# A change to a kernel

A Trainium2 kernel in raw Bass. Each change is traced through the code before it is run; then its result is given, and at the end why.

## The inputs

From the reference program:

~~~python
kernel_name = 'mk_gnn_preln_d4_gnn_r8_87c4cf'
~~~

The reference program's inputs, by name, type and shape:

~~~text
x: float32 [6250, 128]
src: int32 [206250]
dst: int32 [206250]
edge_attr_128: float32 [206250, 128]
edge_attr_2: float32 [206250, 2]
edge_weight: float32 [206250]
L1_gnn_mW1: float32 [258, 128]
L1_gnn_mb1: float32 [128]
L1_gnn_mW2: float32 [128, 128]
L1_gnn_mb2: float32 [128]
L1_gnn_uW1: float32 [256, 128]
L1_gnn_ub1: float32 [128]
L1_gnn_uW2: float32 [128, 128]
L1_gnn_ub2: float32 [128]
L1_gnn_gamma: float32 [128]
L1_gnn_beta: float32 [128]
L2_gnn_weight: float32 [128, 128]
L2_gnn_bias: float32 [128]
L3_gnn_W1: float32 [3, 128, 128]
L3_gnn_b1: float32 [3, 128]
L3_gnn_g1: float32 [3, 128]
L3_gnn_be1: float32 [3, 128]
L3_gnn_W2: float32 [3, 128, 128]
L3_gnn_b2: float32 [3, 128]
L3_gnn_g2: float32 [3, 128]
L3_gnn_be2: float32 [3, 128]
~~~

## The kernel

This version passes the check below. Parts that the changes do not touch are left out, as marked.

~~~python
from contextlib import ExitStack
import concourse.bass as bass
from concourse import mybir
FP32 = mybir.dt.float32
I32 = mybir.dt.int32
ALU = mybir.AluOpType
ACT = mybir.ActivationFunctionType
ENG = mybir.EngineType
NODES = 6250
EDGES = 206250
F = 128
P = 128
BLOCKS = -(-NODES // P)
LAST = NODES - (BLOCKS - 1) * P
TILES = -(-EDGES // P)
TAIL = EDGES - (TILES - 1) * P
SG = -(-(TILES + BLOCKS - 1) // P)
TROWS = SG * P
STEPS = TROWS
U = 16
QUAD = 4
QUADS = U // QUAD
AHEAD = 2 * QUAD
BODIES = STEPS // U
SLOTS = 8
PARTS = 3
KA = 2 * PARTS * PARTS
STAGED = 1 + 4 * BODIES
EPS = 1e-5
FAR = 1 << 20
LAYERS = 3
CHUNK = 4
CHUNKS = BLOCKS // CHUNK
C1 = CHUNKS + 1
WN = 2
WCOLS = WN * BLOCKS
WPB = P // WN
WINDOWS = BLOCKS * WPB
WG = -(-WINDOWS // P)
# ... lines 40 to 43 left out
HOTS = WPB // HW
HSLOTS = 2
# ... lines 46 to 55 stand in the diff
        def sb(name, shape, dt=FP32):
# ... lines 57 to 66 stand in the diff
        step_tab = nc.dram_tensor("step_tab", (2, AHEAD + TROWS), I32).ap()
        body_tab = nc.dram_tensor("body_tab", (2, BODIES + 1, 32), I32).ap()
        blk_row, start_row = body_tab[0], body_tab[1]
        rel_tab = nc.dram_tensor("rel_tab", (1, TROWS * P), BF16).ap()
        at_tab = nc.dram_tensor("at_tab", (TROWS, KA, P), BF16).ap()
        tables = [nc.dram_tensor(f"table{k}", (NODES, F), FP32).ap() for k in range(2)]
        X = sb("X", [P, BLOCKS, F])
        H = sb("H", [P, BLOCKS, F])
        ACC = sb("ACC", [P, BLOCKS, 2 * F + 1])
        T1 = sb("T1", [P, BLOCKS, F])
        BIG = sb("BIG", [P, 2 * NP])
        HT = BIG[:, 0:NP]
        T2 = BIG[:, NP:2 * NP]
# ... lines 80 to 88 left out
        G = G_.rearrange("p (s f) -> p s f", f=F)
        HE = HE_.rearrange("p (s f) -> p s f", f=2 * F + 1)
        DT = DT_.rearrange("p (s f) -> p s f", f=QUAD * P)
        D = [D_[:, k * P:(k + 1) * P] for k in range(U)]
# ... lines 93 to 96 left out
        REL = REL_WT[:, 0:TROWS]
        WT = REL_WT[:, TROWS:2 * TROWS]
        IDX = sb("IDX", [P, QUADS, QUAD], I32)
        T1f = T1[:, :, :].rearrange("p b f -> p (b f)")
        ACCf = ACC[:, :, :].rearrange("p b f -> p (b f)")
# ... lines 102 to 116 stand in the diff
        OR_, at = of_big(at, HSLOTS * HW * WPAD // 2)
        WST_, at = of_big(at, 2 * (2 + PARTS) * WPB * 2)
        assert at <= 2 * NP - WINDOWS
        OW_ = T1f[:, WINDOWS:WINDOWS + HSLOTS * PARTS * HW * WPAD // 2]
# ... lines 121 to 131 stand in the diff
        HP = BIG[:, 0:3 * NP // 2].bitcast(BF16).rearrange("p (b k f) -> p b k f", k=3, f=F)
        CIN = [BIG[:, 3 * NP // 2:2 * NP].bitcast(BF16), REL_WT[:, 0:NP // 2].bitcast(BF16)]
        NB_O, NB_OT, NB_Z, NB_ZT, NB_Y, NB_S = ([ACC[:, 2 * k + par, 0:F] for par in range(2)] for k in range(6))
        ident = sb("ident", [P, P])
        iota = sb("iota", [P, P])
        iotai = T1[:, 1, :].bitcast(I32)
        ones = sb("ones", [P, P])
# ... lines 139 to 154 left out
        g1c = sb("g1c", [P, 1])
        be1c = sb("be1c", [P, 1])
# ... lines 157 to 170 stand in the diff
        dlast = sb("dlast", [P, SG])
        svec = sb("svec", [P, SG])
        sveci = sb("sveci", [P, SG], I32)
        bs = sb("bs", [P, SG])
        b128 = sb("b128", [P, SG])
        ts = sb("ts", [P, SG])
        es = sb("es", [P, SG])
        tsi = sb("tsi", [P, SG], I32)
# ... lines 179 to 202 stand in the diff
        turned, turn_copied = sem("step_rows_turned"), sem("step_table_copied")
        table_out = sem("gather_table_stored")
# ... lines 205 to 207 left out
        relh_ready, rel_out = sem("rel_rows_halved"), sem("rel_table_stored")
        at_gathered, at_high, at_rest, at_out = sem("attr2_rows_gathered"), sem("attr2_part_ready"), sem("attr2_rest_ready"), sem("attr2_table_stored")
# ... lines 210 to 224 left out
        y_stats, y_aggr, y_std, y_rstd = sem("y_stats_ready"), sem("y_mean_var_ready"), sem("y_std_ready"), sem("y_rstd_ready")
        zn_ready, zT_ps, zT_sb = sem("z_normed"), sem("zT_in_psum"), sem("zT_in_sbuf")
# ... lines 227 to 236 stand in the diff
        group_ps, group_out, count_out = sem("group_in_psum"), sem("group_weights_copied"), sem("group_counts_copied")
        mat_out = [sem(f"matrix_block_stored{k}") for k in range(2)]
# ... lines 239 to 316 left out
        def two_ways(eng, overfull, dense, general):
            with eng.If(overfull == 0):
                dense()
            with eng.Else():
# ... lines 321 to 354 stand in the diff
                           (Wgs[:, :], W2g), (bc["mb1"][:, :], mb1.partition_broadcast(P)), (bc["mb2"][:, :], mb2.partition_broadcast(P)),
                           (bc["ub2"][:, :], ub2.partition_broadcast(P)), (bc["gamma"][:, :], gamma.partition_broadcast(P)),
                           (bc["beta"][:, :], beta.partition_broadcast(P)), (bc["bias2g"][:, :], bias2g.partition_broadcast(P)),
                           (ub1c[:, :], ub1.rearrange("(f a) -> f a", a=1))):
# ... lines 359 to 364 stand in the diff
            sp.dma_start(step_tab[1, AHEAD:].rearrange("(g p) -> p g", p=P), esi[:, :], allow_slow_non_contiguous=True).then_inc(step_rows_out, 16)
            sp.wait_ge(step_rows_out, 48)
            for k in range(2):
# ... lines 368 to 376 stand in the diff
            sp.dma_start(flag_tab, flag[:, :]).then_inc(flag_out, 16)
            overfull = flag_of(ENG.SP, sp)
# ... lines 379 to 420 left out
            with sp.Fori(0, LAYERS) as l:
                wait_alone(sp, layer_used, l)
                wait_alone(sp, gelu_done, l * BLOCKS)
                for to, of in ((lw1[:, :], L3W1T[bass.ds(l * F, F), :]), (lw2[:, :], L3W2T[bass.ds(l * F, F), :]),
# ... lines 425 to 428 left out
                    sp.dma_start(to, of).then_inc(layer_in, 16)
                sp.wait_ge(slots_free, STEPS + U)
                sp.wait_ge(h_ready, 4 * C1)
                two_ways(sp, overfull, lambda: load_counts(l), lambda: general_table(H, gelu_done, l * BLOCKS))
            sp.wait_ge(out_ready, 1)
            node_store(sp, out, X, out_stored)
# ... lines 435 to 441 stand in the diff
            pool.memset(ident[:, :], 0.0).then_inc(ident_zero, 1)
            pool.wait_ge(ident_zero, 1)
            pool.affine_select(out=ident[:, :], in_=ident[:, :], compare_op=ALU.not_equal, fill=1.0, base=0,
                               pattern=[[-1, P]], channel_multiplier=1).then_inc(consts, 1)
# ... lines 446 to 465 stand in the diff
            def staged_block(b, par, i):
                at = bass.ds(b * WPB, WPB)
# ... lines 468 to 490 left out
            def gathers(table, at, staged, slots, done):
                stage(0, 0, staged)
                with pool.Fori(0, BODIES) as i:
                    for q in range(QUADS):
                        stage(i * U + (q + 1) * QUAD, (q + 1) % QUADS, staged)
                        pool.wait_ge(staged, at * STAGED + (i * 4 + q + 1))
                        wait_alone(pool, slots, at * STEPS + (i * U + (q + 1) * QUAD))
# ... lines 498 to 503 left out
                wait_alone(pool, general_out, (at + 1) * 32)
                gathers(tables[0], at, general_staged, general_slots, general_gathered)
# ... lines 506 to 519 stand in the diff
                        wait_alone(pool, staged, i * QUADS + q + 1)
                        for u in range(QUAD):
                            pool.indirect_dma_start(G[:, q * QUAD + u, :], None, tables[1],
                                                    bass.IndirectOffsetOnAxis(ap=IDX[:, q, u:u + 1], axis=0)).then_inc(gathered[q], 16)
            pool.wait_ge(table_out, 32)
            pool.sem_inc(idx_free, 1)
            edge_gathers()
            wait_alone(pool, staged, BODIES * QUADS)
# ... lines 528 to 531 left out
        def _(act):
# ... lines 533 to 538 left out
            def relu_norm(n):
                act.wait_ge(norm_ready, n)
                def body(c, nb, par):
                    for j in range(nb):
                        b = c * CHUNK + j
                        last = act.activation(H[:, b, :], X[:, b, :], ACT.Relu, bias=nmr[:, bass.ds(b, 1)], scale=rstd[:, bass.ds(b, 1)])
                    last.then_inc(h_ready, 1)
                chunks(act, body)
            def copy_out(ready, done, to, pair, func=ACT.Copy, base=0, as_blocks=False, **kw):
                def body(c, nb, par):
                    act.wait_ge(ready, base + c + 1)
                    if as_blocks:
                        act.activation(blk(to, c, nb), bank3(pair, par, nb), func, **kw).then_inc(done, 1)
                    else:
                        act.activation(cols(to, c, nb), bank(pair, par, nb), func, **kw).then_inc(done, 1)
                chunks(act, body)
            act.wait_ge(consts, 5)
            stds(1)
            relu_norm(1)
            for k in range(3 * SG):
# ... lines 559 to 564 stand in the diff
                act.activation((LO, CODE, WW)[which][:, k // 3 * 4 * P:k // 3 * 4 * P + n], PS[k % 4][:, 0:n], ACT.Copy).then_inc(wcopied, 1)
            act.sem_inc(group_out, 4)
            act.sem_inc(count_out, 2)
            act.sem_inc(wsum_used, 2)
            def group_copies(b, par, i):
                act.wait_ge(mat_out[par], i * 32)
                act.wait_ge(wsum_ps, b + 1)
                for q in range(GROUPS):
                    act.wait_ge(group_ps, b * GROUPS + q + 1 + RING)
                    for pair, to, done in ((q % 2, CB[par], count_out), (4 + q % 4, WB[par], group_out)):
                        act.activation(
                            to.rearrange("p (h d) -> p h d", d=P)[:, :, q * QW * WN:(q + 1) * QW * WN].rearrange("p h (w j) -> p h w j", j=WN),
                            PS[pair][:, 0:QW * WCOLS].rearrange("p (w h j) -> p h w j", w=QW, j=WN), ACT.Copy).then_inc(done, 1)
            def copied_blocks():
                block_pairs(act, group_copies)
                act.wait_ge(mat_out[0], 32 * 25)
                act.wait_ge(mat_out[1], 32 * 24)
# ... lines 582 to 597 stand in the diff
            copy_out(p_ps, p_sb, T2n, 2, as_blocks=True)
            act.wait_ge(table_out, 32)
            def stage(col, q):
                act.activation(IDX[:, q, :], SRC[:, bass.ds(col, QUAD)], ACT.Copy).then_inc(staged, 1)
            def load_quad(step, q):
                act.dma_start(RELB[:, q, :], rel_tab[:, bass.ds(step * P, QUAD * P)].broadcast_to([P, QUAD * P])).then_inc(relb_in[q], 16)
                act.dma_start(A18[0:KA, q, :].rearrange("k (u e) -> k u e", e=P),
                              at_tab[bass.ds(step, QUAD), :, :].rearrange("u k e -> k u e")).then_inc(a18_in[q], 16)
# ... lines 606 to 646 left out
            with act.Fori(0, LAYERS) as l:
# ... lines 648 to 667 left out
                two_ways(act, overfull, lambda: parts(l), lambda: act.sem_inc(waits_passed, 1))
                wait_alone(act, layer_in, l * 128 + 128)
                staggered(act, ((1, turned_sum), (3, gelu_z), (2, std_z), (4, std_y), (4, layer_out)))
# ... lines 671 to 677 stand in the diff
            mm.then_inc(tau_ready, 1)
            for k in range(3 * SG):
# ... lines 680 to 696 stand in the diff
            def windows(b, par, products):
                for q in range(GROUPS):
# ... lines 699 to 702 left out
                    for j in range(QW):
# ... lines 704 to 706 left out
                        for k in range(PARTS):
                            mm = pe.matmul(PS[4 + q % 4][:, j * WCOLS:(j + 1) * WCOLS], one, OW[:, g % HSLOTS, k, w, 0:WCOLS],
# ... lines 709 to 711 left out
            def block_products(b, par):
                lead, share = 2, 7
                def some(q):
# ... lines 715 to 717 left out
                    if q >= lead:
                        for h in range((q - lead) * share // 2, (q - lead + 1) * share // 2):
                            mm = pe.matmul(PS[2 + par][:, 0:F], WB[par][:, h * P:(h + 1) * P], H[:, h, :], start=(h == 0), stop=(h == BLOCKS - 1))
# ... lines 721 to 724 left out
            def built_blocks():
# ... lines 726 to 729 left out
                last = block_products(BLOCKS - 1, 0)
# ... lines 731 to 733 left out
            def weight_products(base, array):
                def body(b, par, i):
                    pe.wait_ge(wblk_in[par], (i + 1) * 16)
                    pe.wait_ge(wsum_used, base * BLOCKS + b + 1)
                    for h in range(BLOCKS):
                        mm = pe.matmul(PS[par][:, 0:F], WIN[par][:, h * P:(h + 1) * P], array[:, h, :], start=(h == 0), stop=(h == BLOCKS - 1))
# ... lines 740 to 747 left out
            def turn(ready, offset, ps, sb_, array, pair, base=0):
                def body(c, nb, par):
                    pe.wait_ge(ready, c + offset)
                    pe.wait_ge(sb_, base + c)
                    for j in range(nb):
                        mm = pe.transpose(PS[pair + par][:, j * P:(j + 1) * P], array[:, c * CHUNK + j, :], ident[:, :])
                    mm.then_inc(ps, 1)
                chunks_of_pe(body)
            def times(ready, offset, ps, sb_, arrayT, weights, pair, base=0, bias=None):
                def body(c, nb, par):
                    pe.wait_ge(ready, c + offset)
                    pe.wait_ge(sb_, base + c)
                    for j in range(nb):
                        to = PS[pair + par][:, j * P:(j + 1) * P]
# ... lines 762 to 863 left out
        def _(dve):
            links = [0]
            def link(ins):
                ins.then_inc(link_done, 1)
                links[0] += 1
                dve.wait_ge(link_done, links[0])
# ... lines 870 to 888 left out
            def rstds(n):
# ... lines 890 to 892 left out
                dve.scalar_tensor_tensor(nmr[:, :], MV[:, :, 0], -1.0, rstd[:, :], ALU.mult, ALU.mult).then_inc(norm_ready, 1)
            dve.memset(wc[:, :], 0.0).then_inc(a18_clear, 1)
            link(dve.memset(X[:, BLOCKS - 1, :], 0.0))
            dve.sem_inc(acc_ready, 1)
            dve.wait_ge(consts, 5)
# ... lines 898 to 911 stand in the diff
            link(dve.scalar_tensor_tensor(thr[:, :], iota[:, 0:BLOCKS - 1], 1.0, PS[7][:, 0:BLOCKS - 1], ALU.add, ALU.add))
            for g in range(SG):
                last = dve.tensor_scalar(cmp[:, g, :], thr[:, :], svec[:, g:g + 1], None, ALU.is_le, ALU.add, accum_out=bs[:, g:g + 1])
# ... lines 915 to 919 left out
            link(dve.tensor_copy(tsi[:, :], b128[:, :]))
            dve.tensor_scalar(b128[:, :], bs[:, :], float(P), None, ALU.mult)
# ... lines 922 to 941 stand in the diff
                link(dve.tensor_scalar(wmask[:, PARTS:PARTS + 1], svec[:, 0:1], float((j + 1) * 2 * PARTS), None, ALU.is_lt))
                link(dve.tensor_tensor(wmask[:, j:j + 1], wmask[:, j:j + 1], wmask[:, PARTS:PARTS + 1], ALU.mult))
            for j in range(PARTS):
                link(dve.tensor_copy(wpart[j][:, :], wc[:, :]))
                link(dve.tensor_tensor(wc[:, :], wc[:, :], wpart[j][:, :], ALU.subtract))
# ... lines 947 to 978 stand in the diff
            def along(par, k, g, n):
                return WST[:, par, k, g * HW:(g + 1) * HW, :].rearrange("p w (a j) -> p w a j", a=1).broadcast_to([P, HW, n // 4, 4])
            def four(to):
                return to.rearrange("p w (c j) -> p w c j", j=4)
            def added(b, par):
                dve.wait_ge(wsum_ps, b + 3)
                dve.tensor_tensor(X[:, b, :], X[:, b, :], PS[2 + par][:, 0:F], ALU.add).then_inc(wsum_used, 1)
            def onehots(b, par, late):
                wait_alone(dve, ws_ready, b + 1)
                for g in range(HOTS):
                    k = g % HSLOTS
# ... lines 990 to 996 stand in the diff
                        last = dve.tensor_tensor(four(OW[:, k, part, :, :]), four(OR[:, k, 0, :, :]), along(par, 2 + part, g, WPAD), ALU.mult)
                    last.then_inc(hot_ready, 1)
# ... lines 999 to 1047 left out
            def q_out(c, nb, par):
                dve.wait_ge(p_ps, c + 1)
                for j in range(nb):
                    last = dve.tensor_tensor(T1[:, c * CHUNK + j, :], PS[4 + par][:, j * P:(j + 1) * P], bc["mb1"][:, :], ALU.add)
# ... lines 1052 to 1059 left out
            def dve_quad(i, q, b, on):
                def step_onehot(u):
                    if on(0):
                        last = dve.tensor_scalar(D[q * QUAD + u], iota[:, :], REL[:, bass.ds(i * U + q * QUAD + u, 1)], None, ALU.is_equal)
# ... lines 1064 to 1099 left out
                    last = dve.scalar_tensor_tensor(ACC[:, b, 0:F], bc["mb2"][:, :], cn[:, bass.ds(b, 1)], PS[2 + par][:, j * P:(j + 1) * P], ALU.mult, ALU.add)
# ... lines 1101 to 1104 left out
                dve.tensor_tensor(blk(H, c, nb), blk(H, c, nb), wide("ub2", nb), ALU.add).then_inc(s_ready, 1)
# ... lines 1106 to 1159 left out
            with dve.Fori(0, LAYERS) as l:
# ... lines 1161 to 1221 left out
                dve.sem_inc(layer_used, 1)
            dve.wait_ge(gelu_done, LAYERS * BLOCKS)
            def final(c, nb, par):
                dve.tensor_tensor(blk(X, c, nb), blk(X, c, nb), blk(H, c, nb), ALU.add).then_inc(s_ready, 1)
# ... lines 1226 to 1232 stand in the diff
    import numpy as np
    import concourse.bacc as bacc
    from concourse.bass_utils import run_bass_kernel_spmd
    nc = bacc.Bacc("TRN2", target_bir_lowering=False, num_devices=1)
    layout = {"L3_gnn_W1": lambda a: a.transpose(0, 2, 1).reshape(LAYERS * F, F),
# ... lines 1238 to 1246 stand in the diff
    out = nc.dram_tensor("out", (NODES, F), FP32, kind="ExternalOutput").ap()
    build_gnn(nc, *args, out)
    r = run_bass_kernel_spmd(nc, [arrays], core_ids=[0])
    return r.results[0]["out"]
~~~

## The check

Each version is built for the chip and then run in the instruction-level simulator with its race detector on. The run must end, and the outputs must be finite and agree with the reference within bounds. A version can fail by a data race, a semaphore race, a deadlock, NaN or inf, wrong values, a read of memory that it has not written, or a refusal by the build. The simulator fills memory that was never written with NaN and refuses most reads of bytes that still belong to an earlier tile.

## Change 1, to the kernel above

~~~diff
--- before.py
+++ after.py
@@ -46,10 +46,15 @@
 WPAD = 4 * -(-WCOLS // 4)
 BF16 = mybir.dt.bfloat16
 NP = BLOCKS * P
-RUN = P + 1
+HALF = P // WN
+RUN = HALF + 1
+SUP = 2 * P
+SUPS = TROWS * P // SUP
+WCH = 5
+WGC = WG // WCH
 SPECIAL = TROWS
-assert BODIES * U == STEPS and CHUNKS * CHUNK + 1 == BLOCKS and CHUNKS % 2 == 0 and TROWS >= TILES
-def build_gnn(nc, x, src, dst, weight, attr128, attr2, mW1, mb1, mW2, mb2, uW1, ub1, uW2, ub2, gamma, beta,
+assert WCH * WGC == WG and BODIES * U == STEPS and CHUNKS * CHUNK + 1 == BLOCKS and CHUNKS % 2 == 0 and TROWS >= TILES
+def build_gnn(nc, x, rec, dst_rows, ends, sup_ends, attr128, attr2, mW1, mb1, mW2, mb2, uW1, ub1, uW2, ub2, gamma, beta,
               W2g, bias2g, L3W1T, L3b1, L3g1, L3be1, L3W2T, L3b2, L3g2, L3be2, out):
     ctx = ExitStack()
     with ctx:
@@ -57,10 +62,6 @@
             return ctx.enter_context(nc.sbuf_tensor(name, shape, dt))
         def sem(name):
             return ctx.enter_context(nc.semaphore(name))
-        src_rows = nc.dram_tensor("src_rows", (TROWS + 1, P), I32).ap()
-        dst_rows = nc.dram_tensor("dst_rows", (TROWS + 1, P), I32).ap()
-        w_rows = nc.dram_tensor("w_rows", (TROWS + 1, P), FP32).ap()
-        dlast_tab = nc.dram_tensor("dlast_tab", (1, TROWS), FP32).ap()
         flag_tab = nc.dram_tensor("flag_tab", (1, 1), I32).ap()
         weight_mat = nc.dram_tensor("weight_mat", (BLOCKS, P, NP), FP32).ap()
         count_mat = nc.dram_tensor("count_mat", (BLOCKS, P, NP), BF16).ap()
@@ -102,15 +103,14 @@
         LO = T1f[:, 0:WINDOWS // 2].bitcast(BF16)
         CODE = T1f[:, WINDOWS // 2:WINDOWS].bitcast(BF16)
         WW = BIG[:, 2 * NP - WINDOWS:2 * NP]
-        SR = ACCf[:, 0:WG * P].bitcast(I32)
-        DR = ACCf[:, WG * P:WG * (P + RUN)].bitcast(I32)
-        WR = ACCf[:, WG * (P + RUN):WG * (2 * P + RUN)]
-        LOF = BIG[:, 0:WG * P]
-        CODEF = BIG[:, WG * P:2 * WG * P]
-        DLB = BIG[:, 0:TROWS]
-        TJ = BIG[:, TROWS:2 * TROWS]
-        TD = BIG[:, 2 * WG * P:3 * WG * P].bitcast(I32)
-        TDF = BIG[:, WG * P:2 * WG * P]
+        TD = ACCf[:, 0:WG * SUP]
+        RB = ACCf[:, 0:WG * WN * RUN * 3].rearrange("p (g j c r) -> p g j c r", j=WN, c=RUN, r=3)
+        TJ = BIG[:, 0:WGC * SUPS].rearrange("p (k c) -> p k c", c=SUPS)
+        DLBI = BIG[:, WGC * SUPS:(WGC + 1) * SUPS].bitcast(I32)
+        DLB = BIG[:, (WGC + 1) * SUPS:(WGC + 2) * SUPS]
+        LOF = BIG[:, 0:WG * P].rearrange("p (g j c) -> p g j c", j=WN, c=HALF)
+        CODEF = BIG[:, WG * P:2 * WG * P].rearrange("p (g j c) -> p g j c", j=WN, c=HALF)
+        WF = T1f[:, NP - WG * P:NP].rearrange("p (g j c) -> p g j c", j=WN, c=HALF)
         def hots(flat, slots, c):
             return flat.bitcast(BF16).rearrange("p (s k w c) -> p s k w c", s=HSLOTS, k=slots, w=HW)
         OA_, at = of_big(NP, HSLOTS * HW * P // 2)
@@ -121,11 +121,11 @@
         assert WINDOWS + HSLOTS * PARTS * HW * WPAD // 2 <= NP
         OA, OR, OW = hots(OA_, 1, P), hots(OR_, 1, WPAD), hots(OW_, PARTS, WPAD)
         WST = WST_.bitcast(BF16).rearrange("p (a k w j) -> p a k w j", a=2, k=2 + PARTS, w=WPB)
-        RELH0 = WG * (2 * P + RUN)
+        RELH0 = WG * WN * RUN * 3
         RELH = ACCf[:, RELH0:RELH0 + TROWS // 2].bitcast(BF16).rearrange("p (g c) -> p g c", c=P)
-        AT = ACCf[:, 0:SG * 2 * P]
+        AT = T1f[:, NP - SG * 2 * P:NP]
         ATv = AT.rearrange("p (g e c) -> p g e c", e=P, c=2)
-        PT = ACCf[:, SG * 2 * P:SG * 2 * P + SG * PARTS * P].bitcast(BF16).rearrange("p (g k e) -> p g k e", k=2 * PARTS, e=P)
+        PT = BIG[:, 2 * NP - SG * PARTS * P:2 * NP].bitcast(BF16).rearrange("p (g k e) -> p g k e", k=2 * PARTS, e=P)
         WB = [ACCf[:, k * NP:(k + 1) * NP] for k in range(2)]
         CB = [HT.bitcast(BF16)[:, k * NP:(k + 1) * NP] for k in range(2)]
         WIN = [BIG[:, k * NP:(k + 1) * NP] for k in range(2)]
@@ -157,14 +157,16 @@
         b1r = sb("b1r", [1, F])
         b2r = sb("b2r", [1, F])
         w2i = sb("w2i", [P, WG], I32)
-        w2 = sb("w2", [P, WG])
+        wnode = sb("wnode", [P, WN, WG])
         tw = sb("tw", [P, WG])
         twi = sb("twi", [P, WG], I32)
-        wstart = sb("wstart", [P, WG], I32)
+        wstart = sb("wstart", [P, WN, WG], I32)
+        held = sb("held", [P, WN, WG])
         over = sb("over", [P, WG])
         flag = sb("flag", [1, 1], I32)
         WS = sb("WS", [P, 2, WPB])
         iotab = sb("iotab", [P, P], BF16)
+        iotab1 = sb("iotab1", [P, P], BF16)
         thr = sb("thr", [P, BLOCKS - 1])
         thrb = sb("thrb", [P, BLOCKS - 1])
         dlasti = sb("dlasti", [P, SG], I32)
@@ -179,24 +181,21 @@
         bsi = sb("bsi", [P, SG], I32)
         esi = sb("esi", [P, SG], I32)
         es2i = sb("es2i", [P, SG], I32)
-        fill = T1[:, 0, :].bitcast(I32)
         ST = sb("ST", [P, BLOCKS, 6])
         MV = sb("MV", [P, BLOCKS, 2])
         rstd = sb("rstd", [P, BLOCKS])
         nmr = sb("nmr", [P, BLOCKS])
         rcnt = sb("rcnt", [P, BLOCKS])
         cn = sb("cn", [P, BLOCKS])
-        RS = HT[:, 0:SG * P].bitcast(I32).rearrange("p (g c) -> p g c", c=P)
-        RD = HT[:, SG * P:2 * SG * P].bitcast(I32).rearrange("p (g c) -> p g c", c=P)
-        RW = HT[:, 2 * SG * P:3 * SG * P].rearrange("p (g c) -> p g c", c=P)
-        RELF = T2[:, 0:SG * P].rearrange("p (g c) -> p g c", c=P)
+        RS = BIG[:, 2 * NP - SG * 3 * P:2 * NP].rearrange("p (g c r) -> p g c r", c=P, r=3)
+        RELF = BIG[:, 0:SG * P].rearrange("p (g c) -> p g c", c=P)
+        SRCF = BIG[:, SG * P:2 * SG * P].rearrange("p (g c) -> p g c", c=P)
         cmp = T2[:, 2 * SG * P:2 * SG * P + SG * (BLOCKS - 1)].rearrange("p (g b) -> p g b", b=BLOCKS - 1)
-        SRCF = T2[:, SG * P:2 * SG * P].rearrange("p (g c) -> p g c", c=P)
         PS = [ctx.enter_context(nc.psum_tensor(f"ps{k}", [P, 512], FP32)) for k in range(8)]
         waits_passed = sem("waits_passed")
         fill_ready, consts, ident_zero = sem("fill_ready"), sem("consts"), sem("ident_zero")
         x_in, weights_in, layer_in = sem("x_in"), sem("weights_in"), sem("layer_weights_in")
-        rows_in, tail_in, dlast_in = sem("edge_rows_in"), sem("tail_rows_in"), sem("dlast_in")
+        dlast_in = sem("dlast_in")
         cmp_ready, tau_ready, steps_ready = sem("cmp_ready"), sem("tau_ready"), sem("steps_ready")
         step_rows_out, regs_in = sem("step_rows_out"), sem("step_regs_in")
         rows_gathered, rel_ready = sem("step_rows_gathered"), sem("rel_rows_ready")
@@ -227,10 +226,11 @@
         y_ps, y_normed, y_scaled, yn_ready = sem("y_in_psum"), sem("y_normed"), sem("y_scaled"), sem("y_plus_h_ready")
         h_shifted, gelu_done = sem("h_shifted"), sem("layer_out_ready")
         layer_used, out_ready, out_stored = sem("layer_weights_used"), sem("out_ready"), sem("out_stored")
-        dlast_out, dlb_in = sem("dlast_stored"), sem("dlast_rows_in")
-        tw_ready, td_in, wstart_ready, wrows_in = sem("window_tile_ready"), sem("window_tile_in"), sem("window_start_ready"), sem("window_rows_in")
+        dlb_in = sem("tile_ends_in")
+        tw_ready, td_in, wstart_ready = sem("window_tile_ready"), sem("window_tile_in"), sem("window_start_ready")
+        wrows_in = [sem(f"window_rows_in{j}") for j in range(WN)]
         wcode_ready, wturned, wcopied = sem("window_rows_ready"), sem("window_rows_turned"), sem("window_table_copied")
-        dlast_ready = sem("tile_ends_ready")
+        td_counted, at_split = sem("window_tiles_counted"), sem("attr2_split")
         over_ready, over_ps, flag_ready, flag_out = sem("overfull_ready"), sem("overfull_in_psum"), sem("flag_ready"), sem("flag_stored")
         hot_ready, hot_plain = sem("window_onehots_ready"), sem("window_plain_onehots_ready")
         part_staged = sem("block_weight_part_staged")
@@ -321,34 +321,15 @@
                 general()
         T2n = T2[:, :].rearrange("p (b f) -> p b f", f=F)
         ONE = 2 * F
-        ROWS_PARTS = 13
         WCOPIES = 3 * -(-WG // 4)
         block = ctx.enter_context(nc.Block())
         @block.sync
         def _(sp):
+            sp.dma_start(DLBI, sup_ends.broadcast_to([P, SUPS])).then_inc(dlb_in, 16)
+            sp.dma_start(dlasti[:, :], ends).then_inc(dlast_in, 16)
             sp.dma_start(X[:, 0:BLOCKS - 1, :], x[0:(BLOCKS - 1) * P, :].rearrange("(b p) f -> p b f", p=P)).then_inc(x_in, 16)
             sp.wait_ge(acc_ready, 1)
             sp.dma_start(X[0:LAST, BLOCKS - 1, :], x[(BLOCKS - 1) * P:NODES, :]).then_inc(x_in, 16)
-            n0 = (TILES - 1) * P
-            for rows, flat in ((src_rows, src), (dst_rows, dst), (w_rows, weight)):
-                sp.dma_start(rows[0:TILES - 1, :].rearrange("t c -> (t c)").rearrange("(a b) -> a b", a=16),
-                             flat[0:n0].rearrange("(a b) -> a b", a=16)).then_inc(rows_in, 16)
-                sp.dma_start(rows[TILES - 1:TILES, 0:TAIL], flat[n0:EDGES].rearrange("(a b) -> a b", a=1)).then_inc(rows_in, 16)
-                sp.dma_start(rows[SPECIAL:SPECIAL + 1, :], flat[EDGES - P:EDGES].rearrange("(a b) -> a b", a=1)).then_inc(tail_in, 16)
-            sp.wait_ge(fill_ready, 3)
-            for rows, pad in ((dst_rows, fill), (src_rows, iotai), (w_rows, ones)):
-                sp.dma_start(rows[TILES:TROWS, :], pad[0:TROWS - TILES, :]).then_inc(rows_in, 16)
-                sp.dma_start(rows[TILES - 1:TILES, TAIL:P], pad[0:1, TAIL:P]).then_inc(rows_in, 16)
-            sp.wait_ge(tail_in, 48)
-            sp.dma_start(dst_rows[SPECIAL:SPECIAL + 1, 0:P - TAIL], fill[0:1, 0:P - TAIL]).then_inc(rows_in, 16)
-            sp.wait_ge(rows_in, 16 * ROWS_PARTS)
-            full = (TILES - 1) // P
-            sp.dma_start(dlasti[:, 0:full], dst_rows[0:full * P, P - 1:P].rearrange("(g p) c -> p (g c)", p=P),
-                         allow_slow_non_contiguous=True).then_inc(dlast_in, 16)
-            sp.dma_start(dlasti[0:TILES - 1 - full * P, full:full + 1], dst_rows[full * P:TILES - 1, P - 1:P],
-                         allow_slow_non_contiguous=True).then_inc(dlast_in, 16)
-            sp.wait_ge(dlast_ready, 1)
-            sp.dma_start(dlast_tab[0, :].rearrange("(g p) -> p g", p=P), dlast[:, :], allow_slow_non_contiguous=True).then_inc(dlast_out, 16)
             for to, of in ((mW1s[:, 0:F], mW1[0:F, :]), (mW1s[:, F:2 * F], mW1[F:2 * F, :]),
                            *((wc[j * 6 + c * 3:j * 6 + c * 3 + 3, :], mW1[2 * F + c:2 * F + c + 1, :].broadcast_to([3, F])) for j in range(PARTS) for c in range(2)),
                            (mW2s[:, :], mW2), (uW1s[:, 0, :], uW1[0:F, :]), (uW1s[:, 1, :], uW1[F:2 * F, :]), (uW2s[:, :], uW2),
@@ -359,6 +340,7 @@
                 if to.tensor is wc:
                     sp.wait_ge(a18_clear, 1)
                 sp.dma_start(to, of).then_inc(weights_in, 16)
+            sp.wait_ge(consts, 5)
             sp.dma_start(step_tab[:, 0:AHEAD], iotai[0:2, 0:AHEAD]).then_inc(step_rows_out, 16)
             sp.wait_ge(steps_ready, 1)
             sp.dma_start(step_tab[0, AHEAD:].rearrange("(g p) -> p g", p=P), bsi[:, :], allow_slow_non_contiguous=True).then_inc(step_rows_out, 16)
@@ -368,9 +350,6 @@
                 sp.dma_start(body_tab[k, 0:BODIES, 0:AHEAD], step_tab[k, 0:STEPS].rearrange("(i u) -> i u", u=U)[:, 0:AHEAD]).then_inc(regs_in, 16)
                 sp.dma_start(body_tab[k, 0:BODIES, AHEAD:AHEAD + U], step_tab[k, AHEAD:AHEAD + STEPS].rearrange("(i u) -> i u", u=U)).then_inc(regs_in, 16)
                 sp.dma_start(body_tab[k, BODIES:BODIES + 1, 0:AHEAD], step_tab[k:k + 1, STEPS:STEPS + AHEAD]).then_inc(regs_in, 16)
-            sp.wait_ge(dlast_out, 16)
-            sp.wait_ge(turn_copied, 3 * SG)
-            sp.dma_start(DLB, dlast_tab.broadcast_to([P, TROWS])).then_inc(dlb_in, 16)
             sp.wait_ge(relh_ready, 1)
             sp.dma_start(rel_tab[0, :].rearrange("(g p c) -> p g c", p=P, c=P), RELH).then_inc(rel_out, 16)
             sp.wait_ge(flag_ready, 1)
@@ -435,7 +414,6 @@
             sp.wait_ge(out_stored, 32)
         @block.gpsimd
         def _(pool):
-            pool.memset(fill[:, :], FAR).then_inc(fill_ready, 1)
             pool.iota(iotai[:, :], pattern=[[1, P]], base=0, channel_multiplier=0).then_inc(fill_ready, 1)
             pool.memset(ones[:, :], 1.0).then_inc(fill_ready, 1)
             pool.iota(sveci[:, :], pattern=[[P, SG]], base=0, channel_multiplier=1).then_inc(consts, 1)
@@ -446,20 +424,27 @@
             pool.memset(epsc[:, :], EPS).then_inc(consts, 1)
             pool.memset(SRC[:, TROWS:TROWS + U], 0).then_inc(consts, 1)
             pool.iota(w2i[:, :], pattern=[[WN * P, WG]], base=0, channel_multiplier=WN).then_inc(consts, 1)
-            pool.wait_ge(rows_in, 16 * ROWS_PARTS)
+            def chunk_of(j):
+                return range(j * WGC, (j + 1) * WGC)
+            for j in range(WCH):
+                pool.wait_ge(tw_ready, j + 1)
+                for g in chunk_of(j):
+                    pool.indirect_dma_start(TD[:, g * SUP:(g + 1) * SUP].bitcast(I32), None, dst_rows, bass.IndirectOffsetOnAxis(ap=twi[:, g:g + 1], axis=0)
+                                            ).then_inc(td_in, 16)
             pool.wait_ge(steps_ready, 1)
             for g in range(SG):
-                for rows, to in ((src_rows, RS), (dst_rows, RD), (w_rows, RW)):
-                    pool.indirect_dma_start(to[:, g, :], None, rows, bass.IndirectOffsetOnAxis(ap=tsi[:, g:g + 1], axis=0)
-                                            ).then_inc(rows_gathered, 16)
-            pool.wait_ge(tw_ready, 1)
-            for g in range(WG):
-                pool.indirect_dma_start(TD[:, g * P:(g + 1) * P], None, dst_rows, bass.IndirectOffsetOnAxis(ap=twi[:, g:g + 1], axis=0)).then_inc(td_in, 16)
-            pool.wait_ge(wstart_ready, 1)
-            for g in range(WG):
-                for rows, to, n in ((src_rows, SR, P), (dst_rows, DR, RUN), (w_rows, WR, P)):
-                    pool.indirect_dma_start(to[:, g * n:(g + 1) * n], None, rows.rearrange("t (c a) -> (t c) a", a=1),
-                                            bass.IndirectOffsetOnAxis(ap=wstart[:, g:g + 1], axis=0)).then_inc(wrows_in, 16)
+                pool.indirect_dma_start(RS[:, g, :, :].rearrange("p c r -> p (c r)").bitcast(I32), None, rec.rearrange("t c r -> t (c r)"),
+                                        bass.IndirectOffsetOnAxis(ap=tsi[:, g:g + 1], axis=0)).then_inc(rows_gathered, 16)
+            for g in range(SG):
+                pool.indirect_dma_start(AT[:, g * 2 * P:(g + 1) * 2 * P], None, attr2.rearrange("e (c a) -> (e c) a", a=1),
+                                        bass.IndirectOffsetOnAxis(ap=es2i[:, g:g + 1], axis=0)).then_inc(at_gathered, 16)
+            pool.wait_ge(td_counted, 1)
+            for j in range(WN):
+                for k in range(WCH):
+                    pool.wait_ge(wstart_ready, j * WCH + k + 1)
+                    for g in chunk_of(k):
+                        pool.indirect_dma_start(RB[:, g, j, :, :].rearrange("p c r -> p (c r)").bitcast(I32), None, rec.rearrange("t c r -> (t c) r"),
+                                                bass.IndirectOffsetOnAxis(ap=wstart[:, j, g:g + 1], axis=0)).then_inc(wrows_in[j], 16)
             pool.sem_inc(slots_free, U)
             pool.sem_inc(general_slots, SLOTS)
             pool.wait_ge(wcopied, WCOPIES)
@@ -506,14 +491,6 @@
             nothing = lambda: pool.sem_inc(waits_passed, 1)
             overfull = flag_of(ENG.Pool, pool)
             two_ways(pool, overfull, staged_blocks, lambda: general(0))
-            for g in range(SG):
-                pool.indirect_dma_start(AT[:, g * 2 * P:(g + 1) * 2 * P], None, attr2.rearrange("e (c a) -> (e c) a", a=1),
-                                        bass.IndirectOffsetOnAxis(ap=es2i[:, g:g + 1], axis=0)).then_inc(at_gathered, 16)
-            for k in range(PARTS - 1):
-                pool.wait_ge(at_high, 2 * (k + 1))
-                for c in range(2):
-                    to = PT[:, :, c * PARTS + PARTS - 1, :] if k else ATv[:, :, :, c]
-                    pool.tensor_tensor(to, ATv[:, :, :, c], PT[:, :, c * PARTS + k, :], ALU.subtract).then_inc(at_rest, 1)
             def edge_gathers():
                 with pool.Fori(0, BODIES) as i:
                     for q in range(QUADS):
@@ -559,6 +536,18 @@
                 act.wait_ge(turned, k + 1)
                 act.activation((SRC, REL, WT)[k % 3][:, k // 3 * P:(k // 3 + 1) * P], PS[k % 4][:, 0:P], ACT.Copy).then_inc(turn_copied, 1)
             act.activation(RELH, RELF, ACT.Copy).then_inc(relh_ready, 1)
+            act.wait_ge(at_gathered, 16 * SG)
+            for k in range(PARTS - 1):
+                if k:
+                    act.wait_ge(at_rest, 2 * k)
+                for c in range(2):
+                    act.activation(PT[:, :, c * PARTS + k, :], ATv[:, :, :, c], ACT.Copy).then_inc(at_high, 1)
+            act.wait_ge(at_rest, 2 * (PARTS - 1))
+            for j in range(PARTS):
+                act.dma_start(at_tab[:, j * 2 * PARTS:(j + 1) * 2 * PARTS, :].rearrange("(g p) k e -> p g (k e)", p=P),
+                              PT.rearrange("p g k e -> p g (k e)")).then_inc(at_out, 16)
+            act.wait_ge(at_out, 16 * PARTS)
+            act.wait_ge(step_rows_out, 48)
             for k in range(WCOPIES):
                 which, n = k % 3, min(4 * P, WINDOWS - k // 3 * 4 * P)
                 act.wait_ge(wturned, k + 1)
@@ -582,16 +571,6 @@
             act.wait_ge(rel_out, 16)
             overfull = flag_of(ENG.Activation, act)
             two_ways(act, overfull, copied_blocks, lambda: act.sem_inc(waits_passed, 1))
-            act.wait_ge(at_gathered, 16 * SG)
-            for k in range(PARTS - 1):
-                if k:
-                    act.wait_ge(at_rest, 2 * k)
-                for c in range(2):
-                    act.activation(PT[:, :, c * PARTS + k, :], ATv[:, :, :, c], ACT.Copy).then_inc(at_high, 1)
-            act.wait_ge(at_rest, 2 * (PARTS - 1))
-            for j in range(PARTS):
-                act.dma_start(at_tab[:, j * 2 * PARTS:(j + 1) * 2 * PARTS, :].rearrange("(g p) k e -> p g (k e)", p=P),
-                              PT.rearrange("p g k e -> p g (k e)")).then_inc(at_out, 16)
             stds(2)
             relu_norm(2)
             copy_out(hT_ps, hT_sb, HT, 0)
@@ -671,7 +650,7 @@
         @block.tensor
         def _(pe):
             pe.wait_ge(consts, 5)
-            pe.wait_ge(fill_ready, 3)
+            pe.wait_ge(fill_ready, 2)
             for g in range(SG):
                 pe.wait_ge(cmp_ready, g + 1)
                 mm = pe.matmul(PS[7][:, 0:BLOCKS - 1], ones[:, :], cmp[:, g, :], start=(g == 0), stop=(g == SG - 1))
@@ -680,17 +659,19 @@
                 pe.wait_ge(rel_ready, k // 3 * 2 + min(k % 3 + 1, 2))
                 if k >= 4:
                     pe.wait_ge(turn_copied, k - 3)
-                pe.transpose(PS[k % 4][:, 0:P], (SRCF, RELF, RW)[k % 3][:, k // 3, :], ident[:, :]).then_inc(turned, 1)
+                of = (SRCF[:, k // 3, :], RELF[:, k // 3, :], RS[:, k // 3, :, 2])[k % 3]
+                pe.transpose(PS[k % 4][:, 0:P], of, ident[:, :]).then_inc(turned, 1)
             for k in range(WCOPIES):
-                pe.wait_ge(wcode_ready, k % 3 + 1)
+                pe.wait_ge(wcode_ready, min(k // 3 * 4 + 3, WG - 1) // WGC + 1)
                 pe.wait_ge(turn_copied, 3 * SG)
                 if k >= 4:
                     pe.wait_ge(wcopied, k - 3)
                 for g in range(k // 3 * 4, min(k // 3 * 4 + 4, WG)):
-                    mm = pe.transpose(PS[k % 4][:, g % 4 * P:(g % 4 + 1) * P], (LOF, CODEF, WR)[k % 3][:, g * P:(g + 1) * P], ident[:, :])
+                    of = (LOF, CODEF, WF)[k % 3][:, g, :, :].rearrange("p j c -> p (j c)")
+                    mm = pe.transpose(PS[k % 4][:, g % 4 * P:(g % 4 + 1) * P], of, ident[:, :])
                 mm.then_inc(wturned, 1)
             pe.wait_ge(over_ready, 1)
-            pe.matmul(PS[7][0:1, 0:WG], ones[:, 0:1], over[:, :], start=True, stop=True).then_inc(over_ps, 1)
+            pe.matmul(PS[7][0:1, 0:1], ones[:, 0:1], over[:, 0:1], start=True, stop=True).then_inc(over_ps, 1)
             pe.wait_ge(flag_out, 16)
             pe.wait_ge(wcopied, WCOPIES)
             pe.sem_inc(group_ps, RING)
@@ -898,14 +879,22 @@
             link(dve.tensor_copy(iota[:, :], iotai[:, :]))
             link(dve.tensor_copy(iotab[:, :], iotai[:, :]))
             link(dve.tensor_copy(svec[:, :], sveci[:, :]))
-            link(dve.tensor_copy(w2[:, :], w2i[:, :]))
-            link(dve.memset(dlast[:, :], float(FAR)))
-            link(dve.tensor_scalar(thrb[:, :], iota[:, 0:BLOCKS - 1], 1.0, float(P), ALU.add, ALU.mult))
-            dve.wait_ge(dlast_in, 32)
-            full = (TILES - 1) // P
-            dve.tensor_copy(dlast[:, 0:full], dlasti[:, 0:full])
-            link(dve.tensor_copy(dlast[0:TILES - 1 - full * P, full:full + 1], dlasti[0:TILES - 1 - full * P, full:full + 1]))
-            dve.sem_inc(dlast_ready, 1)
+            link(dve.tensor_copy(wnode[:, 0, :], w2i[:, :]))
+            dve.tensor_scalar(wnode[:, 1, :], wnode[:, 0, :], 1.0, None, ALU.add)
+            dve.tensor_scalar(iotab1[:, :], iota[:, :], 1.0, None, ALU.add)
+            dve.tensor_scalar(thrb[:, :], iota[:, 0:BLOCKS - 1], 1.0, float(P), ALU.add, ALU.mult)
+            def chunk(array, k):
+                return array[:, k * WGC:(k + 1) * WGC]
+            dve.wait_ge(dlb_in, 16)
+            link(dve.tensor_copy(DLB, DLBI))
+            for k in range(WCH):
+                for n in range(WGC):
+                    g = k * WGC + n
+                    last = dve.tensor_scalar(TJ[:, n, :], DLB, wnode[:, 0, g:g + 1], None, ALU.is_lt, ALU.add, accum_out=tw[:, g:g + 1])
+                link(last)
+                dve.tensor_copy(chunk(twi, k), chunk(tw, k)).then_inc(tw_ready, 1)
+            dve.wait_ge(dlast_in, 16)
+            link(dve.tensor_copy(dlast[:, :], dlasti[:, :]))
             for g in range(SG):
                 dve.tensor_scalar(cmp[:, g, :], thrb[:, :], dlast[:, g:g + 1], None, ALU.is_gt).then_inc(cmp_ready, 1)
             dve.wait_ge(tau_ready, 1)
@@ -922,20 +911,23 @@
             link(dve.tensor_copy(bsi[:, :], bs[:, :]))
             link(dve.tensor_copy(esi[:, :], es[:, :]))
             dve.tensor_scalar(es2i[:, :], es[:, :], 2.0, None, ALU.mult).then_inc(steps_ready, 1)
+            for k in range(WCH):
+                dve.wait_ge(td_in, 16 * WGC * (k + 1))
+                for n in range(WGC):
+                    g = k * WGC + n
+                    tile = TD[:, g * SUP:(g + 1) * SUP]
+                    last = dve.tensor_scalar(tile, tile.bitcast(I32), wnode[:, 0, g:g + 1], None, ALU.is_lt, ALU.add, accum_out=over[:, g:g + 1])
+                link(last)
+                link(dve.scalar_tensor_tensor(chunk(tw, k), chunk(tw, k), float(SUP), chunk(over, k), ALU.mult, ALU.add))
+                dve.tensor_copy(chunk(wstart[:, 0, :], k), chunk(tw, k)).then_inc(wstart_ready, 1)
+            dve.sem_inc(td_counted, 1)
             dve.wait_ge(x_in, 32)
             statistics(X, 1)
             rstds(1)
-            dve.wait_ge(rows_gathered, 16 * 3 * SG)
             for g in range(SG):
-                dve.tensor_copy(SRCF[:, g, :], RS[:, g, :]).then_inc(rel_ready, 1)
-                dve.tensor_scalar(RELF[:, g, :], RD[:, g, :], b128[:, g:g + 1], None, ALU.subtract).then_inc(rel_ready, 1)
-            dve.wait_ge(turn_copied, 3 * SG)
-            dve.wait_ge(regs_in, 96)
-            dve.wait_ge(dlb_in, 16)
-            for g in range(WG):
-                link(dve.tensor_scalar(TJ, DLB, w2[:, g:g + 1], None, ALU.is_lt, ALU.add, accum_out=tw[:, g:g + 1]))
-            dve.wait_ge(relh_ready, 1)
-            dve.tensor_copy(twi[:, :], tw[:, :]).then_inc(tw_ready, 1)
+                dve.wait_ge(rows_gathered, 16 * SG)
+                dve.tensor_copy(SRCF[:, g, :], RS[:, g, :, 0].bitcast(I32)).then_inc(rel_ready, 1)
+                dve.tensor_scalar(RELF[:, g, :], RS[:, g, :, 1].bitcast(I32), b128[:, g:g + 1], None, ALU.subtract).then_inc(rel_ready, 1)
             dve.wait_ge(weights_in, 16 * 20)
             for j in range(PARTS):
                 link(dve.tensor_scalar(wmask[:, j:j + 1], svec[:, 0:1], float(j * 2 * PARTS), None, ALU.is_ge))
@@ -947,32 +939,38 @@
             link(dve.tensor_scalar(wc[:, :], wpart[0][:, :], wmask[:, 0:1], None, ALU.mult))
             link(dve.scalar_tensor_tensor(wc[:, :], wpart[1][:, :], wmask[:, 1:2], wc[:, :], ALU.mult, ALU.add))
             link(dve.scalar_tensor_tensor(w18[:, :], wpart[2][:, :], wmask[:, 2:3], wc[:, :], ALU.mult, ALU.add))
-            dve.wait_ge(td_in, 16 * WG)
-            link(dve.tensor_copy(TDF, TD))
-            for g in range(WG):
-                last = dve.tensor_scalar(TDF[:, g * P:(g + 1) * P], TDF[:, g * P:(g + 1) * P], w2[:, g:g + 1], None, ALU.is_lt, ALU.add, accum_out=over[:, g:g + 1])
-            link(last)
-            link(dve.scalar_tensor_tensor(tw[:, :], tw[:, :], float(P), over[:, :], ALU.mult, ALU.add))
-            dve.tensor_copy(wstart[:, :], tw[:, :]).then_inc(wstart_ready, 1)
-            dve.wait_ge(wrows_in, 16 * 3 * WG)
-            link(dve.tensor_scalar(CODEF.bitcast(I32), SR, P - 1, None, ALU.bitwise_and))
-            link(dve.tensor_copy(LOF, CODEF.bitcast(I32)))
-            link(dve.tensor_scalar(SR, SR, 7, 1, ALU.logical_shift_right, ALU.logical_shift_left))
-            DR3 = DR.rearrange("p (g c) -> p g c", c=RUN)
-            for g in range(WG):
-                dve.tensor_scalar(over[:, g:g + 1], DR3[:, g, P:RUN], w2[:, g:g + 1], float(WN), ALU.subtract, ALU.is_lt)
-                last = dve.tensor_scalar(CODEF[:, g * P:(g + 1) * P], DR3[:, g, 0:P], w2[:, g:g + 1], None, ALU.subtract)
-            link(last)
+            for k in range(PARTS - 1):
+                dve.wait_ge(at_high, 2 * (k + 1))
+                for c in range(2):
+                    to = PT[:, :, c * PARTS + PARTS - 1, :] if k else ATv[:, :, :, c]
+                    dve.tensor_tensor(to, ATv[:, :, :, c], PT[:, :, c * PARTS + k, :], ALU.subtract).then_inc(at_rest, 1)
+            dve.wait_ge(turned, 3 * SG)
+            dve.wait_ge(relh_ready, 1)
+            for j in range(WN):
+                for k in range(WCH):
+                    dve.wait_ge(wrows_in[j], 16 * WGC * (k + 1))
+                    for g in range(k * WGC, (k + 1) * WGC):
+                        own = RB[:, g, j, :, 1]
+                        last = dve.tensor_scalar(own, own.bitcast(I32), wnode[:, j, g:g + 1], None, ALU.is_equal, ALU.add, accum_out=held[:, j, g:g + 1])
+                    link(last)
+                    if j + 1 < WN:
+                        link(dve.tensor_tensor(chunk(tw, k), chunk(tw, k), chunk(held[:, j, :], k), ALU.add))
+                        dve.tensor_copy(chunk(wstart[:, j + 1, :], k), chunk(tw, k)).then_inc(wstart_ready, 1)
+                    part = slice(k * WGC, (k + 1) * WGC)
+                    number = RB[:, part, j, 0:HALF, 0].bitcast(I32)
+                    low, code = LOF[:, part, j, :], CODEF[:, part, j, :]
+                    dve.tensor_scalar(low.bitcast(I32), number, P - 1, None, ALU.bitwise_and)
+                    link(dve.tensor_scalar(code.bitcast(I32), number, 7, 1, ALU.logical_shift_right, ALU.logical_shift_left))
+                    dve.tensor_copy(low, low.bitcast(I32))
+                    dve.tensor_copy(WF[:, part, j, :], RB[:, part, j, 0:HALF, 2])
+                    last = dve.scalar_tensor_tensor(code, code.bitcast(I32), float(j + 1), RB[:, part, j, 0:HALF, 1], ALU.add, ALU.mult)
+                    if j == WN - 1:
+                        last.then_inc(wcode_ready, 1)
+            link(dve.tensor_scalar(held[:, :, :].rearrange("p j g -> p (j g)"), held[:, :, :].rearrange("p j g -> p (j g)"), HALF + 0.5, None, ALU.is_gt, ALU.add,
+                                   accum_out=over[:, 0:1]))
             dve.sem_inc(over_ready, 1)
-            FARR = DR[:, 0:WG * P].bitcast(FP32)
-            link(dve.tensor_scalar(FARR, CODEF, float(WN), 4096.0, ALU.is_ge, ALU.mult))
-            link(dve.tensor_tensor(CODEF, CODEF, FARR, ALU.add))
-            link(dve.tensor_copy(FARR, SR))
-            link(dve.tensor_tensor(CODEF, CODEF, FARR, ALU.add))
-            dve.sem_inc(wcode_ready, 3)
             dve.wait_ge(over_ps, 1)
-            link(dve.tensor_reduce(tw[0:1, 0:1], PS[7][0:1, 0:WG], op=ALU.add, axis=mybir.AxisListType.X))
-            dve.tensor_copy(flag[:, :], tw[0:1, 0:1]).then_inc(flag_ready, 1)
+            dve.tensor_copy(flag[:, :], PS[7][0:1, 0:1]).then_inc(flag_ready, 1)
             dve.wait_ge(wcopied, WCOPIES)
             def across(row, n):
                 return row[:, 0:n].rearrange("p (a c j) -> p a c j", a=1, j=4).broadcast_to([P, HW, n // 4, 4])
@@ -990,7 +988,7 @@
                     if late and g == HOTS // 2:
                         added(b - 2, par)
                     dve.wait_ge(group_ps, b * GROUPS + (2 * g + RING - 2))
-                    dve.tensor_tensor(four(OR[:, k, 0, :, :]), across(iotab, WPAD), along(par, 1, g, WPAD), ALU.is_equal).then_inc(hot_plain, 1)
+                    dve.tensor_tensor(four(OR[:, k, 0, :, :]), across(iotab1, WPAD), along(par, 1, g, WPAD), ALU.is_equal).then_inc(hot_plain, 1)
                     dve.tensor_tensor(four(OA[:, k, 0, :, :]), across(iotab, P), along(par, 0, g, P), ALU.is_equal)
                     dve.wait_ge(hot_plain, b * HOTS + g + 1)
                     for part in range(PARTS):
@@ -1226,7 +1224,7 @@
             chunks(dve, final)
             dve.wait_ge(s_ready, 8 * C1)
             dve.sem_inc(out_ready, 1)
-_INS = ["x", "src", "dst", "edge_weight", "edge_attr_128", "edge_attr_2", "L1_gnn_mW1", "L1_gnn_mb1", "L1_gnn_mW2", "L1_gnn_mb2",
+_INS = ["x", "rec", "dst_rows", "ends", "sup_ends", "edge_attr_128", "edge_attr_2", "L1_gnn_mW1", "L1_gnn_mb1", "L1_gnn_mW2", "L1_gnn_mb2",
         "L1_gnn_uW1", "L1_gnn_ub1", "L1_gnn_uW2", "L1_gnn_ub2", "L1_gnn_gamma", "L1_gnn_beta", "L2_gnn_weight", "L2_gnn_bias",
         "L3_gnn_W1", "L3_gnn_b1", "L3_gnn_g1", "L3_gnn_be1", "L3_gnn_W2", "L3_gnn_b2", "L3_gnn_g2", "L3_gnn_be2"]
 def kernel(**inputs):
@@ -1238,9 +1236,18 @@
               "L3_gnn_W2": lambda a: a.transpose(0, 2, 1).reshape(LAYERS * F, F),
               "L3_gnn_g1": lambda a: a.reshape(LAYERS * F, 1),
               "L3_gnn_be1": lambda a: a.reshape(LAYERS * F, 1)}
+    src, dst = np.asarray(inputs["src"], np.int32), np.asarray(inputs["dst"], np.int32)
+    rec = np.empty((TROWS + 1, P, 3), np.int32)
+    flat = rec[0:TROWS].reshape(TROWS * P, 3)
+    flat[:, 0], flat[:, 1], flat[:, 2] = 0, FAR, 0
+    flat[0:EDGES, 0], flat[0:EDGES, 1], flat[0:EDGES, 2] = src, dst, np.asarray(inputs["edge_weight"], np.float32).view(np.int32)
+    rec[SPECIAL] = flat[EDGES - P:EDGES]
+    rec[SPECIAL, 0:P - TAIL, 1] = FAR
+    dst_rows = flat[:, 1].reshape(SUPS, SUP)
+    laid = {"rec": rec, "dst_rows": dst_rows, "ends": rec[0:TROWS, P - 1, 1].reshape(SG, P).T, "sup_ends": dst_rows[:, SUP - 1].reshape(1, SUPS)}
     arrays, args = {}, []
     for name in _INS:
-        a = np.asarray(inputs[name])
+        a = laid[name] if name in laid else np.asarray(inputs[name])
         a = np.ascontiguousarray(layout[name](a) if name in layout else a)
         arrays[f"in_{name}"] = a
         args.append(nc.dram_tensor(f"in_{name}", a.shape, mybir.dt.from_np(a.dtype), kind="ExternalInput").ap())
~~~

### Trace

1. Hunks in order.
- Constants: HALF=64, RUN=65, SUP=256, SUPS=832, WCH=5, WGC=5. Inputs are now rec, dst_rows, ends and sup_ends. The DRAM staging tensors go.
- Overlays: TD, RB and RELH in ACCf; TJ, DLBI, DLB, LOF, CODEF, RS, RELF, SRCF and PT in BIG; WF and AT in T1f.
- Small tiles: wnode, wstart per j, held, iotab1.
- Semaphores: rows_in, tail_in, dlast_out and dlast_ready go; wrows_in becomes a list of two; td_counted is added.
- sp: host tables are loaded directly; waits on fill_ready and dlast are dropped; consts is waited for before the iotai read.
- pool: gathers of TD by chunk, then RS, AT and RB; the attr2 subtractions leave.
- act: the attr2 split moves before the WCOPIES loop.
- pe: fill_ready 2, RS weight column, wcode_ready by chunk, one-column over product.
- dve: window search in chunks, subtractions, match and code, flag. The host builds rec.

2. Sizes. TILES=1612, TAIL=42, SG=13, TROWS=1664, WINDOWS=3136, WG=25, NP=6272. WCH*WGC=25, so the assert holds. RB needs 25*2*65*3=9750 columns, RELH takes 9750..10582, and ACC has 12593. BIG has 12544: TJ 0..4160, DLBI 4160..4992, DLB 4992..5824, RS and PT both 7552..12544, cmp 9600..10224, LOF 0..3200, CODEF 3200..6400, WW 9408..12544. T1f: LO and CODE 0..3136, AT 2944..6272, WF 3072..6272.

3. Does RS overwrite cmp while cmp is in use? The pool gathers RS after `steps_ready`, raised by the es2i instruction, which follows the tau wait and the linked threshold work. PE's reads of cmp precede tau_ready. Closed.

4. Does PT overwrite RS? ACT writes PT after its loop has waited for `turned` up to 39. PE waits rel_ready before its transposes, so the DVE reads of RS are done by then as well. Closed by `act.wait_ge(turned, k + 1)`.

5. LOF/CODEF over RELF/SRCF: DVE waits `turned` 39 and `relh_ready` 1 first, so PE and ACT have finished. WW over PT: ACT waits `at_out` 48 before the copies. Both close.

6. WF over AT: DVE's second subtraction needs at_high 4, which is after ACT's last read of ATv, and WF is written later by DVE. CODE against WF: they share 3072..3136. ACT writes CODE there at k=16 and k=19, after wturned 17; PE reads WF g=0 at k=2. Closed. LO over iotai (128..256): ACT waits `step_rows_out` 48, so the DMA that reads iotai has completed.

7. The attr2 chain. ACT k=0 raises at_high to 2, DVE subtracts in place into ATv and raises at_rest to 2, ACT k=1 raises at_high to 4, DVE writes PT part 2 and at_rest reaches 4. The second DVE read of ATv is ordered through ACT. The pool gathers AT before anything that waits on these, so there is no cycle.

8. Host data. Flat is a view of rec; padding is src 0, dst FAR, weight 0. SPECIAL holds the last 128 edges with the first 86 dst entries set to FAR, as before. Tile 1611 ends in FAR, matching the old dlast fill. For node 6398, 805 super-rows end below it, so row 805 is read; start is 206250 and start+65 lies inside 213120 rows.

9. Codes. With j=0 the code is (hi*2+1)*match, with j=1 (hi*2+2)*match. `iotab1` holds 1..128, so code 0 matches nothing. Duplicated reads past the node are masked by is_equal. A degree above 64 gives held=65 > 64.5 and sets the flag. `code` and `low` int results are linked before their reads. The last instruction of j=1 raises wcode_ready; PE waits 1,2,3,4,4,5,5 for groups ending at 3,7,11,15,19,23,24. Correct.

10. TD over by RB: `dve.sem_inc(td_counted, 1)` is a sequencer increment, but each chunk has `link(last)`, so the TD accesses are finished. Closed.

11. Now the counts on the gather semaphores. The pool issues for j=0..4: `pool.wait_ge(tw_ready, j + 1)`, then five gathers each `.then_inc(td_in, 16)`. DVE raises tw_ready through all five chunks before it waits on any td_in, so all 25 gathers can be in flight together. DVE then waits `dve.wait_ge(td_in, 16 * WGC * (k + 1))`: 80, 160, 240, 320, 400. Can 80 be met by other increments than those of gathers 0..4?

12. By the Trainium skill's DMA page, a gpsimd DMA has each of 16 engines post +1, the engines finish independently, and two DMAs in flight on one semaphore can pass a partial count before the first has landed. Example: fifteen engines are six gathers in, giving 90, and one engine is at gather 3: 80 is passed with gather 4 short of a share. Then DVE reads TD[:, 4*256:5*256] too early. Nothing between the issue and the wait excludes this; tw_ready does not depend on td_in. Only the final wait of 400 is exact.

13. The same for `wrows_in[j]`: waits at 80..400 over five chunks. For j=0, wstart_ready is raised per chunk from step 11's loop with no wait on wrows_in in between, so all 25 gathers can be outstanding when DVE waits for 80. Splitting by j keeps j=0 and j=1 apart, not the chunks. The replaced code waited only on totals, `16 * WG` and `16 * 3 * WG`, and the remaining code gives each in-flight group its own semaphore (gathered[q], relb_in[q], wblk_in[par]).

14. Remaining: `dve.wait_ge(regs_in, 96)` is removed; through the flag it may have ordered body_tab for other engines. The lines with the register loads are left out, so this stays open. PE's fill_ready 2 matches two increments. The iotai read on sp after consts 5 follows the pool's in-order work. The flag copy reads one PSUM column after over_ps.

15. Weighing. Layout, arithmetic and progress hold. The fault found is the partial count over several gathers in flight on td_in, met first, then on wrows_in. It is possible on schedules rather than certain in values, but a detector of ambiguous waits would be expected to report it before any numbers are compared. The chance of passing rests on the simulator treating one gather queue as completing in order. The forecast is a semaphore race at the td_in wait for 80.

Verdict before the run: it fails with a semaphore race (chance of passing: 40 in 100).

### Result

The version failed with a semaphore race.

~~~text
SemaphoreRace: DVE (I-7386) waits for semaphore $193 window_tile_in >= 80, which can be met by Pool (I-445) (incremented it to 16), Pool (I-448) (incremented it to 32), Pool (I-451) (incremented it to 48), Pool (I-454) (incremented it to 64), Pool (I-457) (incremented it to 80) and also by Pool (I-509) (incremented it to 336), Pool (I-512) (incremented it to 352), Pool (I-515) (incremented it to 368), Pool (I-518) (incremented it to 384), Pool (I-521) (incremented it to 400): on hardware the wait may pass after either.
~~~

## Trying a fix

Steps 11 and 12 found it: window_tile_in >= 80 can be met by gathers I-445 to I-457 or, per the message, by I-509 to I-521. Step 13 found the same in wrows_in. Each chunk needs its own semaphore; the later rounds can reuse it, being ordered behind the earlier waits.

~~~diff
--- before.py
+++ after.py
@@ -228,6 +228,6 @@
         layer_used, out_ready, out_stored = sem("layer_weights_used"), sem("out_ready"), sem("out_stored")
         dlb_in = sem("tile_ends_in")
-        tw_ready, td_in, wstart_ready = sem("window_tile_ready"), sem("window_tile_in"), sem("window_start_ready")
-        wrows_in = [sem(f"window_rows_in{j}") for j in range(WN)]
+        tw_ready, wstart_ready = sem("window_tile_ready"), sem("window_start_ready")
+        chunk_in = [sem(f"window_chunk_in{k}") for k in range(WCH)]
         wcode_ready, wturned, wcopied = sem("window_rows_ready"), sem("window_rows_turned"), sem("window_table_copied")
         td_counted, at_split = sem("window_tiles_counted"), sem("attr2_split")
@@ -431,5 +431,5 @@
                 for g in chunk_of(j):
                     pool.indirect_dma_start(TD[:, g * SUP:(g + 1) * SUP].bitcast(I32), None, dst_rows, bass.IndirectOffsetOnAxis(ap=twi[:, g:g + 1], axis=0)
-                                            ).then_inc(td_in, 16)
+                                            ).then_inc(chunk_in[j], 16)
             pool.wait_ge(steps_ready, 1)
             for g in range(SG):
@@ -445,5 +445,5 @@
                     for g in chunk_of(k):
                         pool.indirect_dma_start(RB[:, g, j, :, :].rearrange("p c r -> p (c r)").bitcast(I32), None, rec.rearrange("t c r -> (t c) r"),
-                                                bass.IndirectOffsetOnAxis(ap=wstart[:, j, g:g + 1], axis=0)).then_inc(wrows_in[j], 16)
+                                                bass.IndirectOffsetOnAxis(ap=wstart[:, j, g:g + 1], axis=0)).then_inc(chunk_in[k], 16)
             pool.sem_inc(slots_free, U)
             pool.sem_inc(general_slots, SLOTS)
@@ -913,5 +913,5 @@
             dve.tensor_scalar(es2i[:, :], es[:, :], 2.0, None, ALU.mult).then_inc(steps_ready, 1)
             for k in range(WCH):
-                dve.wait_ge(td_in, 16 * WGC * (k + 1))
+                dve.wait_ge(chunk_in[k], 16 * WGC)
                 for n in range(WGC):
                     g = k * WGC + n
@@ -949,5 +949,5 @@
             for j in range(WN):
                 for k in range(WCH):
-                    dve.wait_ge(wrows_in[j], 16 * WGC * (k + 1))
+                    dve.wait_ge(chunk_in[k], 16 * WGC * (j + 2))
                     for g in range(k * WGC, (k + 1) * WGC):
                         own = RB[:, g, j, :, 1]
~~~

Each chunk semaphore is awaited at 80, 160 and 240, always the full total issued so far. The j=0 gathers follow `td_counted`, and each j=1 gather follows the `wstart_ready` increment behind its chunk's j=0 wait, so none can fill an earlier count. Three semaphores become five, which probably fits. No new wait is added, so no cycle arises. The remaining risk is a hidden fault, such as the removed `regs_in` wait of step 14; passing is more likely than not. Chance of passing: 71 in 100.

The patched version passed the check.

The pass confirms that counts of 80, 160 and 240 on five chunk semaphores leave no ambiguous wait for the checker; the patched version was not run on a chip. It cures the fault at both places and adds no wait. The `wrows_in` hunks were not tested alone. "Each chunk needs its own semaphore" is too strong: holding the Pool queue back between chunks would also do. That five semaphores fit rested on left-out lines; the build accepted them.

## Why change 1 failed

A wait for at least a count of increments by DMAs in flight is safe from an increment that it did not count only if that increment is ordered after the wait, or after the increments that the wait counted. By the Trainium skill's DMA page, a gpsimd DMA's 16 engines each post +1 and finish independently, so issue order on one queue gives no such order. Before the change the waits `16 * WG` and `16 * 3 * WG` asked for everything issued on their semaphores.

A chip could be harmed: DVE could count `TD` bytes that have not landed and form a wrong `wstart`. The skill page reports such stale reads on trn2; this version was not run there.

The trace in hindsight. The forecast was right, and steps 11 and 12 decided it. Step 13's second place, `wrows_in[j]`, has the same form; the message does not name it, and the patched version removes it as well.

Step 14 left `regs_in` open because it rested on left-out lines. The patched version also lacks that DVE wait and passes, so the doubt is settled for this checker and the executed paths only. Step 15's doubt, whether one gather queue counts as completing in order, is settled: it does not.

To carry over. When one wait for a DMA total is split into waits per chunk, check whether later chunks' DMAs can already be in flight on the same semaphore before the earlier chunk has landed; if they can, a partial count does not show which chunk has landed.
